# A change to a kernel

A Trainium2 kernel in raw Bass. Each change is traced through the code before it is run; then its result is given, and at the end why.

## The inputs

From the reference program:

~~~python
kernel_name = 'mk_xattn_ffn_d2_seqx_r4_72b4b3'
~~~

The reference program's inputs, by name, type and shape:

~~~text
x: float32 [8, 256, 256]
ctx_1024: float32 [8, 256, 256]
fside_Bx16xSxS2_0: float32 [8, 16, 256, 256]
mask_Bx1xSxS2_ik1: int32 [8, 1, 256, 256]
L0_xattn_W: float32 [256, 256]
L0_xattn_b: float32 [256]
L0_ffn_weight: float32 [256, 256]
L1_xattn_Wq: float32 [256, 256]
L1_xattn_Wk: float32 [256, 256]
L1_xattn_Wv: float32 [256, 256]
L1_xattn_Wo: float32 [256, 256]
L1_xattn_W1: float32 [1024, 256]
L1_xattn_b1: float32 [1024]
L1_xattn_W2: float32 [256, 1024]
L1_xattn_b2: float32 [256]
L1_xattn_g1: float32 [256]
L1_xattn_be1: float32 [256]
L1_xattn_g2: float32 [256]
L1_xattn_be2: float32 [256]
L1_ffn_Wr: float32 [256, 8]
L1_ffn_W1: float32 [8, 256, 1024]
L1_ffn_b1: float32 [8, 1024]
L1_ffn_W2: float32 [8, 1024, 256]
L1_ffn_b2: float32 [8, 256]
~~~

## The kernel

This version passes the check below. Parts that the changes do not touch are left out, as marked.

~~~python
from contextlib import ExitStack
import numpy as np
import concourse.bass as bass
from concourse import mybir
ALU = mybir.AluOpType
ACT = mybir.ActivationFunctionType
AX_X = mybir.AxisListType.X
F32 = mybir.dt.float32
F32R = mybir.dt.float32r
BF16 = mybir.dt.bfloat16
FP16 = mybir.dt.float16
I32 = mybir.dt.int32
U32 = mybir.dt.uint32
P = 128
NB, SEQ, D = 8, 256, 256
H, DK = 16, 16
QT = SEQ // P
DC = D // P
FF = 1024
FC = FF // P
NTILE = NB * QT
E = 8
CAP = max(4, -(-NB * SEQ * 2 // E))
ST = CAP // P
PAIRS = H // 2
UNITS = QT * PAIRS
# ... lines 27 to 35 left out
GROUP, SLOTS = 4, 4
A, C = "A", "C"
SEGMENTS = ("A0", "A1", "A2", "C0", "A3", "C1", "A4", "C2", "A5", "C3", "A6", "C4", "A7", "C5", "C6", "C7")
PLACE = {(name[0], int(name[1])): g for g, name in enumerate(SEGMENTS)}
ALL_UNITS = len(SEGMENTS) * UNITS
LAST_SLOT = ALL_UNITS + 3 * UNITS
def slots_of(b):
    a, c = PLACE[A, b] * UNITS, PLACE[C, b] * UNITS
    early, late = a - UNITS, c - UNITS
    at = dict(
        ln_a=early + 1 if b < 3 else early - 4, ln_a_apply=early + 2 if b < 3 else early - 3,
        k_a=early, x_biased=early + 3, q_a=early + 5, q_a_low=early + 6, mask=early + 5, va=early + 7,
        oa=a + 19, wa=(a + 20, a + 21), x1=a + 21, ln_b_apply=a + 22, hb=a + 24, had=(a + 25, a + 26),
        quant=(a + 26, a + 27), qi=a + 29, tern=a + 30, yq=a + 30, x2=a + 31,
        k=(late + 1, late + 2), k_high=late + 2, k_low=late + 3, ln_c=late, ln_c_apply=late + 1, xc=late + 3,
        q=(late + 4, late + 5), q_high=late + 5, q_low=late + 6, v=(late + 8, late + 9), v_copy=late + 9, vc=late + 10,
        xq=late + 8 if b == 0 else PLACE[C, b - 1] * UNITS + 24,
        oc=c + 21, wo=(c + 22, c + 23), y=c + 23, ln_f_apply=c + 24, z=c + 26, yb=c + 25,
        f1=tuple(c + 16 + n for n in (12, 13, 14, 15, 16, 17, 18, 19)),
        f1_copy=tuple(c + 16 + n for n in (13, 15, 17, 19)), gelu=c + 37,
        f2=tuple(c + 32 + n for n in (7, 8, 11, 12, 13, 14, 15, 16)),
        y_ffn=c + 48, ln_g=c + 49, g_scale=c + 50, x3=c + 51, ln_r=c + 53, ln_r_apply=c + 56,
# ... lines 58 to 64 stand in the diff
    if b == 4:
        at.update(f2=tuple(c + 32 + n for n in (11, 12, 12, 13, 13, 14, 15, 16)))
    if b == 6:
        at.update(k=(late + 2, late + 2), k_high=late + 2, k_low=late + 3, xc=late + 5, q=(late + 6, late + 6),
                  q_high=late + 6, q_low=late + 7, v=(late + 8, late + 8), v_copy=late + 8, vc=late + 9)
    if b > 4:
        at.update(f2=tuple(c + 32 + n for n in (7, 7, 8, 8, 9, 9, 10, 10)), y_ffn=c + 42, ln_g=c + 42, g_scale=c + 43,
                  x3=c + 44, ln_r=c + 45, ln_r_apply=c + 46, xr=c + 52, logit=c + 53, logit_copy=c + 53)
    if b > 5:
        at.update(gelu=c + 36)
    if b == 7:
        at.update(xr=c + 47, logit=c + 48, logit_copy=c + 48)
    return at
AT = [slots_of(b) for b in range(NB)]
def wait(eng, sem, value):
    if not (isinstance(value, int) and value <= 0):
        eng.wait_ge(sem, value)
def build(nc, a, out):
    with ExitStack() as ctx:
        def sb(name, shape, dt=F32):
            return ctx.enter_context(nc.sbuf_tensor(name, shape, dt))
        def psum(name, shape=(P, 512), dt=F32):
            return ctx.enter_context(nc.psum_tensor(name, list(shape), dt))
        def sem(name):
            return ctx.enter_context(nc.semaphore(name))
        normed_dram = nc.dram_tensor("normed_dram", [NB * SEQ, D], F32).ap()
        parts_dram = nc.dram_tensor("parts_dram", [2, 2, P, DC, SEQ], F32).ap()
        x_all = sb("x_all", [P, NTILE, D])
        neg_max = sb("neg_max", [P, 4, 2])
        o_inv = sb("o_inv", [P, 2, 8, 1])
        q_amax = sb("q_amax", [P, QT])
        q_scale = sb("q_scale", [P, QT])
        q_inv = sb("q_inv", [P, QT])
        logits = sb("logits", [P, NTILE, E])
        w_b_abs = sb("w_b_abs", [P, DC])
        w_b_scale = sb("w_b_scale", [P, DC])
        w_b_half = sb("w_b_half", [P, DC, 2])
        w_b_row = sb("w_b_row", [P, D])
        cols = sb("cols", [P, 2 * DC + FC])
        rows = sb("rows", [P, 4, D])
# ... lines 105 to 110 stand in the diff
        rstd = {k: sb(f"rstd_{k}", [P, QT]) for k in "ABCFGR"}
        nrm_r = sb("nrm_R", [P, QT, D])
        bits = sb("bits", [P, ROUNDS, CANDS * E], I32)
        moe_f32 = sb("moe_f32", [P, 3 * P + ST + 1 + NTILE + 1])
        comp = sb("comp", [P, ST, 5])
        idx = [sb(f"idx{i}", [P, ST], U32) for i in range(4)]
        gate1 = sb("gate_part", [P, ST])
        gate = [sb(f"gate{i}", [P, ST]) for i in range(4)]
        b1e = sb("b1e", [P, E, FC])
        layer_memory = ExitStack()
        def lay(name, shape, dt=F32):
            return layer_memory.enter_context(nc.sbuf_tensor(name, shape, dt))
        bias_t = lay("bias_t", [P, SLOTS, GROUP, SEQ])
        ctxT = {k: lay(f"ctxT_{k}", [P, DC, SEQ]) for k in (A, C)}
        v_raw = {k: lay(f"v_raw_{k}", [P, QT, D]) for k in (A, C)}
        v_rest = lay("v_rest", [P, QT, D])
        v_parts = [lay(f"v_parts_{k}", [P, QT, H, VW], BF16) for k in range(2)]
        mask_int = lay("mask_int", [P, QT, SEQ], I32)
        mask_add = lay("mask_add", [P, QT, SEQ])
        part_h, part_l = lay("part_h", [P, DC, SEQ], F32R), lay("part_l", [P, DC, SEQ], F32R)
        q_stack, k_stack = {}, {}
        q_stack[0] = lay("q_stack_0", [P, 2, 4, DC, SEQ], F32R)
        k_stack[0] = lay("k_stack_0", [P, 4, DC, SEQ], F32R)
        q_stack[1] = lay("q_stack_1", [P, 2, 4, DC, SEQ], F32R)
# ... lines 135 to 190 left out
        early = sb("early", [P, NTILE, E])
# ... lines 192 to 194 left out
        slot = sb("slot", [P, NTILE, E])
# ... lines 196 to 215 left out
        ps_o = [psum(f"ps_o{i}") for i in range(2)]
        ps_m = [psum(f"ps_m{i}") for i in range(2)]
        ld = {n: sem(f"ld_{n}") for n in ("x0", "x1", "x", "w_b", "rows", "w", "const", "ctxT_A", "ctxT_C", "v_A", "mask",
                                          "bias0", "bias1", "bias2", "bias3", "k_stack", "q_stack", "w1e", "w2e", "b2e", "moe_const")}
        scores_ready = sem("scores_ready")
        neg_ready = sem("neg_ready")
        exp_ready = sem("exp_ready")
        pt_ready = sem("pt_ready")
        hi_ready = sem("hi_ready")
        lo_ready = sem("lo_ready")
        pv_done = sem("pv_done")
        o_copied = sem("o_copied")
        o_add1 = sem("o_add1")
        o_add2 = sem("o_add2")
        o_inv_ready = sem("o_inv_ready")
        o_ready = sem("o_ready")
        ln_bn = {k: sem(f"ln_{k}_bn") for k in "ABCFGR"}
        ln_stats = {k: sem(f"ln_{k}_stats") for k in "ABCFGR"}
        ln_eps = {k: sem(f"ln_{k}_eps") for k in "ABCFGR"}
        ln_rstd = {k: sem(f"ln_{k}_rstd") for k in "ABCFGR"}
# ... lines 236 to 242 stand in the diff
            "k_out", "v_out", "v_copied", "vc_step", "vc_ready",
            "xc_T", "xc_T_copied", "q_out", "xq_kept",
            "oc_T", "oc_T_copied", "wo_out", "y_ready", "yb_ready",
            "z_T", "z_T_copied", "f1_out", "f1_copied", "gelu_done", "f2_out", "yf_ready",
            "g_scaled", "g_added", "x3_ready", "xr_T", "xr_T_copied", "logit_out", "logit_ready",
            "stored_x", "stored_n", "const_done", "wb_step", "wb_T", "wb_copied",
            "q_capped", "rt_step", "rt_exp", "rank_step", "rank_count", "sel_out", "slot_out", "slots_ready",
            "onehot_ready", "comp_out", "comp_copied", "idx_ready", "gate_step", "gate_ready",
            "gathered", "xg_T", "xT_c0", "xT_ready", "w1_out", "w1_used", "act_done", "hid_ready", "w2_out", "y_added",
            "w1_hi", "w1_lo", "w2_hi", "w2_lo", "xT_hi",
            "y_gated", "scattered", "flag_ready",
        )}
        S = sems
        def wait_apart(eng, *counts):
            counts = [(x, v if isinstance(v, int) else eng.to_reg(v)) for x, v in counts]
            eng.wait_ge(ld["const"], 16 * N_CONST)
            for x, v in counts:
                wait(eng, x, v)
        def pe_transposes(bank, src, idn, last_sem):
            for c in range(DC):
# ... lines 263 to 283 left out
        def norm_c(b):
            return nrm["A"] if b == NB - 1 else nrm["C"]
# ... lines 286 to 289 left out
        def segment(U):
            g, u = divmod(U, UNITS)
            return SEGMENTS[g][0], int(SEGMENTS[g][1]), g, u
        def pe_scores(pe, U):
            kind, b, g, u = segment(U)
            qt = u // PAIRS
            if u == 0:
                pe.wait_ge(ld["k_stack"], (g + 1) * (16 * K_LOADS))
                pe.wait_ge(ld["q_stack"], (g + 1) * (16 * Q_LOADS))
            wait(pe, neg_ready, U - 1)
            for i, h in enumerate(unit_heads(u)):
                c, j = divmod(h // 2, 4)
                ins = nc.tensor.matmul(ps_s[U % 2][:, i * SEQ:(i + 1) * SEQ],
                                       q_stack[g % 2][:, h % 2, j, c, qt * P:(qt + 1) * P],
                                       k_stack[g % 2][:, j, c, :], start=True, stop=True)
            ins.then_inc(scores_ready, 1)
        def pe_prob_transposes(pe, U):
            pe.wait_ge(exp_ready, U + 1)
            wait(pe, lo_ready, U - 1)
            for i in range(2):
                for kb in range(QT):
                    ins = nc.tensor.matmul(ps_t[U % 2][:, (i * QT + kb) * P:(i * QT + kb + 1) * P],
                                           probs[:, U % 2, i, kb * P:(kb + 1) * P], ident[:, :],
                                           start=True, stop=True, is_transpose=True)
            ins.then_inc(pt_ready, 1)
        def pe_values(pe, U):
# ... lines 316 to 319 left out
            if u == 0:
                pe.wait_ge(S["va_ready"] if kind == A else S["vc_ready"], b + 1)
# ... lines 322 to 334 left out
        def pe_prepare_a(pe, t, b):
            if t == AT[b]["q_a"]:
                pe.wait_ge(ln_done["A"], b + 1)
                if b == 1:
                    pe.wait_ge(S["wb_copied"], 2)
                if b > 0:
                    pe.wait_ge(S["part_l"], part_number(A, b, "k"))
# ... lines 342 to 345 left out
                pe_transposes(ps_m[1], nrm["A"], ident, S["qa_T"])
        def pe_rest(pe, t, b):
            at = AT[b]
            if t == at["oa"]:
                wait(pe, o_ready, PLACE[A, b] * 4 + 4)
# ... lines 351 to 353 left out
                if b == 1:
                    pe.wait_ge(S["part_l"], part_number(C, 0, "k") + 1)
# ... lines 356 to 359 left out
                if b == 7:
                    pe.wait_ge(S["part_l"], part_number(C, 6, "k") + 1)
                pe_transposes(ps_m[0], attn, ident, S["oa_T"])
# ... lines 363 to 369 left out
            if t == at["hb"]:
                pe.wait_ge(ln_done["B"], b + 1)
                pe_transposes(ps_m[0], nrm["B"], ident, S["hb_T"])
# ... lines 373 to 379 left out
            if t == at["qi"]:
                pe.wait_ge(S["q_int_ready"], b + 1)
                for c in range(DC):
                    for n in range(QT):
                        ins = nc.tensor.matmul(ps_m0_bf16(c * QT + n), q_int[:, n, c * P:(c + 1) * P],
                                               ident_b[:, :], start=True, stop=True, is_transpose=True)
# ... lines 386 to 390 left out
        def pe_prepare_c(pe, t, b):
            at = AT[b]
            for n in range(2):
                if t == at["k"][n]:
# ... lines 395 to 402 left out
                    ins = pe_features(ps_m[0], ctxT[C], w_k, n)
                    if n == 1:
                        ins.then_inc(S["k_out"], 1)
            if t == at["xc"]:
                pe.wait_ge(ln_done["C"], b + 1)
                if b < 2:
                    pe.wait_ge(S["part_l"], part_number(A, b + 2, "q") + 1)
# ... lines 410 to 413 left out
                pe_transposes(ps_m[1], norm_c(b), ident, S["xc_T"])
# ... lines 415 to 421 left out
            for n in range(2):
                if t == at["v"][n]:
                    if n == 0:
                        pe.wait_ge(S["part_l"], part_number(C, b, "q") + 1)
                    ins = pe_tokens(ps_m[1], ctxT[C], w_v, n)
                    if n == 1:
                        ins.then_inc(S["v_out"], 1)
        def pe_finish(pe, t, b):
            at = AT[b]
            if t == at["oc"]:
                wait(pe, o_ready, PLACE[C, b] * 4 + 4)
                if b == 5:
                    pe.wait_ge(S["part_l"], part_number(C, 7, "k") + 1)
                if b < 5:
                    pe.wait_ge(S["part_l"], part_number(C, b + 1, "k") + 1)
                if b > 5:
                    pe.wait_ge(S["f1_copied"], 4 * b - 1)
                pe_transposes(ps_m[0], attn, ident, S["oc_T"])
# ... lines 440 to 446 left out
            if t == at["z"]:
                pe.wait_ge(ln_done["F"], b + 1)
                pe_transposes(ps_m[0], nrm["F"], ident, S["z_T"])
# ... lines 450 to 470 left out
            for n in range(FC):
                if t == at["f2"][n]:
                    if n == 0:
                        pe.wait_ge(S["gelu_done"], b + 1)
                        if b < 4:
                            pe.wait_ge(S["part_l"], part_number(A, b + 4, "q") + 1)
# ... lines 477 to 486 left out
            if t == at["xr"]:
# ... lines 488 to 494 left out
                pe_transposes(ps_m[1], nrm["R"], ident, S["xr_T"])
# ... lines 496 to 504 left out
        def pe_layers(pe):
            for t in range(-UNITS, LAST_SLOT):
# ... lines 507 to 516 left out
                for b in range(NB):
# ... lines 518 to 529 left out
        nrm_used = {"A": S["qa_T"], "B": S["hb_T"], "C": S["xc_T"], "F": S["z_T"], "G": S["x3_ready"], "R": S["xr_T"]}
        def ve_ln_apply(ve, k, b, src, dst=None):
# ... lines 532 to 534 left out
            for t in range(QT):
                ins = nc.vector.tensor_scalar(dst[:, t, :], src(t), mv[k][:, t, 0:1], rstd[k][:, t:t + 1],
                                              ALU.subtract, ALU.mult)
            ins.then_inc(ln_done[k], 1)
        def xtile(b):
            return lambda t: x_all[:, 2 * b + t, :]
        def xpair(b):
            return x_all[:, 2 * b:2 * b + 2, :]
        def tokens(bank):
            return bank[:, :].rearrange("p (t d) -> p t d", t=QT)
        def ve_neg_scores(ve, U):
            kind, b, g, u = segment(U)
            qt = u // PAIRS
            slot, round_ = u // 2 % SLOTS, u // 2 // SLOTS
            if u == 0 and kind == A:
                ve.wait_ge(S["mask_ready"], b + 1)
            if u % 2 == 0 and kind == C:
                ve.wait_ge(ld[f"bias{slot}"], b * 32 + 16 * (round_ + 1))
            wait(ve, exp_ready, U - 3)
            ve.wait_ge(scores_ready, U + 1)
            for i, h in enumerate(unit_heads(u)):
                add = mask_of(b)[:, qt, :] if kind == A else bias_t[:, slot, h % GROUP, :]
                ins = nc.vector.tensor_tensor_reduce(neg[:, U % 4, i, :], ps_s[U % 2][:, i * SEQ:(i + 1) * SEQ], add,
                                                     -1.0, 3.0e38, ALU.add, ALU.min, neg_max[:, U % 4, i:i + 1])
            ins.then_inc(neg_ready, 1)
        def ve_low_part(ve, U):
            wait(ve, pv_done, U - 3)
            ve.wait_ge(hi_ready, U + 1)
            nc.vector.tensor_tensor(p_lo[:, U % 4, :], ps_t[U % 2][:, :], p_hi[:, U % 4, :],
                                    ALU.subtract).then_inc(lo_ready, 1)
        def ve_part_low(ve, n, src, scale):
            wait(ve, S["out_l"], n * 16)
            ve.wait_ge(S["part_h"], n + 1)
            nc.vector.scalar_tensor_tensor(flat(part_l), src, scale, flat(part_h).bitcast(F32),
                                           ALU.mult, ALU.subtract).then_inc(S["part_l"], 1)
        def ve_prepare_a(ve, t, b):
            at = AT[b]
# ... lines 572 to 577 stand in the diff
                ve_part_low(ve, part_number(A, b, "q"), ps_m[1][:, :], DK ** -0.5)
        def ve_rest(ve, t, b):
            at = AT[b]
            if t == at["x1"]:
                ve.wait_ge(S["x_biased"], b + 1)
                ve.wait_ge(S["wa_out"], b + 1)
                nc.vector.tensor_tensor(xpair(b), tokens(ps_m[0]), xpair(b), ALU.add).then_inc(S["x1_ready"], 1)
                ve.wait_ge(S["x1_ready"], b + 1)
                ve_ln_stats(ve, "B", b, xtile(b))
            if t == at["ln_b_apply"]:
                ve_ln_apply(ve, "B", b, xtile(b))
            if t == at["quant"][0]:
                step = b * 4
                ve.wait_ge(S["had_out"], b + 1)
                nc.vector.tensor_reduce(q_amax[:, :], tokens(ps_m[0]), AX_X,
                                        ALU.max, apply_absolute_value=True).then_inc(S["q_step"], 1)
                ve.wait_ge(S["q_step"], step + 1)
                nc.vector.tensor_scalar(q_scale[:, :], q_amax[:, :], 1e-5, 1.0 / 7.0,
                                        ALU.max, ALU.mult).then_inc(S["q_step"], 1)
                ve.wait_ge(S["q_step"], step + 2)
                nc.vector.reciprocal(q_inv[:, :], q_scale[:, :]).then_inc(S["q_step"], 1)
# ... lines 599 to 618 left out
        def ve_prepare_c(ve, t, b):
# ... lines 620 to 623 left out
            if t == at["ln_c_apply"]:
                if b == NB - 1:
                    ve.wait_ge(S["qa_T"], NB)
# ... lines 627 to 669 left out
        def ve_layers(ve):
            for t in range(-UNITS, LAST_SLOT):
# ... lines 672 to 682 left out
                for b in range(NB):
# ... lines 684 to 686 left out
                for b in range(NB):
# ... lines 688 to 695 left out
        def ac_high_part(ac, U):
            wait(ac, pv_done, U - 3)
            ac.wait_ge(pt_ready, U + 1)
            nc.scalar.activation(p_hi[:, U % 4, :], ps_t[U % 2][:, :], ACT.Copy).then_inc(hi_ready, 1)
        def ac_part_high(ac, n, src, scale):
            wait(ac, S["part_l"], n)
            wait(ac, S["out_h"], n * 16)
            nc.scalar.activation(flat(part_h), src, ACT.Copy, scale=scale).then_inc(S["part_h"], 1)
        def ac_prepare_a(ac, t, b):
            at = AT[b]
            if t == at["k_a"]:
                ac.wait_ge(ld["ctxT_A"], b * 16 + 16)
                ac_part_high(ac, part_number(A, b, "k"), flat(ctxT[A]), 1.0)
            if t == at["q_a"]:
                ac.wait_ge(S["qa_T"], b + 1)
                ac_part_high(ac, part_number(A, b, "q"), ps_m[1][:, :], DK ** -0.5)
# ... lines 712 to 771 left out
        def ac_layers(ac):
            for t in range(-UNITS, LAST_SLOT):
# ... lines 774 to 782 left out
                for b in range(NB):
# ... lines 784 to 790 left out
            po.wait_ge(ln_eps[k], b + 1)
            nc.gpsimd.tensor_tensor(rstd[k][:, :], var_eps[k][:, :], half_neg[:, :], ALU.pow).then_inc(ln_rstd[k], 1)
        def po_split_values(po, k, b, n, step_sem, ready_sem):
            raw = v_raw[k][:, :, :].rearrange("p t (h d) -> p t h d", h=H)
            rest = v_rest[:, :, :].rearrange("p t (h d) -> p t h d", h=H)
            part = [v_parts[PLACE[k, b] % 2][:, :, :, i * DK:(i + 1) * DK] for i in range(3)]
            if n > 0:
                po.wait_ge(step_sem, 4 * b + n)
            for t in range(QT):
                if n == 0:
                    ins = nc.gpsimd.tensor_copy(part[0][:, t], raw[:, t])
                if n == 1:
                    ins = nc.gpsimd.tensor_tensor(rest[:, t], raw[:, t], part[0][:, t], ALU.subtract)
                if n == 2:
                    ins = nc.gpsimd.tensor_copy(part[1][:, t], rest[:, t])
                if n == 3:
                    ins = nc.gpsimd.tensor_tensor(raw[:, t], rest[:, t], part[1][:, t], ALU.subtract)
                if n == 4:
                    ins = nc.gpsimd.tensor_copy(part[2][:, t], raw[:, t])
            ins.then_inc(step_sem if n < 4 else ready_sem, 1)
        def po_prepare_a(po, t, b):
# ... lines 812 to 818 stand in the diff
                nc.gpsimd.tensor_tensor(part_l[:, :, :], ctxT[A][:, :, :], part_h[:, :, :].bitcast(F32),
                                        ALU.subtract).then_inc(S["part_l"], 1)
            if t == at["x_biased"]:
                po.wait_ge(ld["rows"], 16 * 4)
                po.wait_ge(ln_done["A"], b + 1)
                nc.gpsimd.tensor_tensor(xpair(b), xpair(b), rows[:, 0:1, :].to_broadcast([P, QT, D]),
                                        ALU.add).then_inc(S["x_biased"], 1)
            if t == at["mask"]:
                po.wait_ge(ld["mask"], b * 16 + 16)
                wait(po, neg_ready, 0 if b < 2 else PLACE[A, 0 if b == 2 else b - 1] * UNITS + UNITS)
                nc.gpsimd.tensor_scalar(mask_of(b)[:, :, :], mask_int[:, :, :], 0, MASKED,
                                        ALU.is_equal, ALU.mult).then_inc(S["mask_ready"], 1)
            for n in range(5):
                if t == at["va"] + n:
                    if n == 0:
                        po.wait_ge(ld["v_A"], b * 16 + 16)
                        wait(po, pv_done, max(PLACE[A, b] - 1, 0) * UNITS)
                    po_split_values(po, A, b, n, S["va_step"], S["va_ready"])
        def po_rest(po, t, b):
            at = AT[b]
            if t == at["x1"]:
# ... lines 840 to 843 left out
        def po_prepare_c(po, t, b):
# ... lines 845 to 851 left out
            for n in range(5):
                if t == at["vc"] + n:
                    if n == 0:
                        po.wait_ge(S["v_copied"], b + 1)
                        po.wait_ge(pv_done, (PLACE[C, b] - 1) * UNITS)
# ... lines 857 to 879 left out
        def po_o_normalise(po, half):
# ... lines 881 to 883 left out
            nc.gpsimd.tensor_tensor(o_sum[:, i, :, :], o_raw[:, i, :, 0:DK], o_raw[:, i, :, DK:2 * DK],
                                    ALU.add).then_inc(o_add1, 1)
            po.wait_ge(o_add1, half + 1)
            nc.gpsimd.tensor_tensor(o_sum[:, i, :, :], o_sum[:, i, :, :], o_raw[:, i, :, 2 * DK:3 * DK],
                                    ALU.add).then_inc(o_add2, 1)
            po.wait_ge(o_add2, half + 1)
            po.wait_ge(o_inv_ready, half + 1)
            if j == 0 and g > 0:
                before = SEGMENTS[g - 1]
                po.wait_ge(S["oa_T"] if before[0] == A else S["oc_T"], int(before[1]) + 1)
            dst = attn[:, qt, i * P:(i + 1) * P].rearrange("p (h d) -> p h d", h=8)
            nc.gpsimd.tensor_tensor(dst, o_sum[:, i, :, :], o_inv[:, i, :, :].to_broadcast([P, 8, DK]),
                                    ALU.mult).then_inc(o_ready, 1)
        def po_layers(po):
            for t in range(-UNITS, LAST_SLOT):
                if half_at(t) is not None:
                    po_o_normalise(po, half_at(t))
                if t == 0:
                    po_zero_stack(po)
                for b in range(NB):
                    po_prepare_a(po, t, b)
# ... lines 905 to 914 stand in the diff
                ins.then_inc(S["wb_step"], 1)
# ... lines 916 to 921 stand in the diff
                step(nc.vector.tensor_scalar(w_b_half[:, :, 0], w_b_scale[:, :], 0.5, None, ALU.mult))
                step(nc.vector.tensor_scalar(w_b_half[:, :, 1], w_b_scale[:, :], -0.5, None, ALU.mult))
            if s == 1:
                for c in range(DC):
                    step(nc.vector.tensor_scalar(w_b_pos[:, c, :], w_b[:, c, :], w_b_half[:, c, 0:1], None, ALU.is_gt))
                    step(nc.vector.tensor_scalar(w_b_negv[:, c, :], w_b[:, c, :], w_b_half[:, c, 1:2], None, ALU.is_lt))
            if s == 2:
                for c in range(DC):
                    step(nc.vector.tensor_copy(w_b_bc[:, c, :], w_b_scale[:, c:c + 1].to_broadcast([P, P])))
                step(nc.vector.tensor_tensor(w_b_tern[:, :, :], w_b_pos[:, :, :], w_b_negv[:, :, :], ALU.subtract))
        N_START = 11
        def pe_start(pe, s):
            if s != 3:
                return
            pe.wait_ge(S["wb_step"], N_START)
            wait(pe, S["part_l"], 2)
            pe_transposes(ps_m[0], w_b_tern, ident, S["wb_T"])
            for c in range(DC):
                ins = nc.tensor.matmul(ps_m[1][:, c * P:(c + 1) * P], w_b_bc[:, c, :], ident[:, :],
                                       start=True, stop=True)
            ins.then_inc(S["wb_T"], 1)
        def ac_start(ac, s):
            if s != 3:
                return
            ac.wait_ge(S["wb_T"], 2)
# ... lines 947 to 952 stand in the diff
                    ins = nc.gpsimd.memset(v_parts[k][:, t, :, 3 * DK:VW], 1.0)
            ins.then_inc(S["const_done"], 1)
            po.wait_ge(S["const_done"], 2)
        def po_zero_stack(po):
            nc.gpsimd.memset(q_stack[1][:, :, :, :, :].bitcast(F32), 0.0).then_inc(S["q_zero_1"], 1)
        ps_h = [ps_s[0], ps_s[1], ps_t[0]]
        ps_c = ps_t[1]
        def tok(ap):
            return ap[:, :, :].rearrange("p t e -> p (t e)")
        def every_tile(ap):
            return ap[:, :, :].to_broadcast([P, NTILE, E])
        def every_expert(ap):
            return ap[:, :, :].to_broadcast([P, NTILE, E])
        N_ROUTE = 5 + 6
        def ve_route(ve):
            done = [0]
            def step(ins):
                ins.then_inc(S["rt_step"], 1)
                done[0] += 1
                ve.wait_ge(S["rt_step"], done[0])
            ve.wait_ge(ld["moe_const"], 16 * N_MOE_CONST)
            ve.wait_ge(S["logit_ready"], NB)
            step(nc.vector.tensor_reduce(rt_max[:, :, :], logits[:, :, :], AX_X, ALU.max))
            step(nc.vector.tensor_tensor(rt_shift[:, :, :], logits[:, :, :], every_expert(rt_max), ALU.subtract))
# ... lines 977 to 988 left out
            step(nc.vector.tensor_tensor(score_r1[:, :, :], score[:, :, :], info[:, :, :, 2], ALU.subtract))
            step(nc.vector.tensor_copy(info[:, :, :, 3], score_r1[:, :, :]))
            step(nc.vector.tensor_tensor(score_r2[:, :, :], score_r1[:, :, :], info[:, :, :, 3], ALU.subtract))
# ... lines 992 to 1039 left out
        def ve_slots(ve):
# ... lines 1041 to 1052 left out
            step(nc.vector.tensor_tensor(early[:, :, :], ps_m[1][:, 0:P].rearrange("p (t e) -> p t e", e=E),
                                         every_tile(room), ALU.is_lt))
            step(nc.vector.tensor_tensor(tied[:, :, :], early[:, :, :], equal[:, :, :], ALU.mult))
# ... lines 1056 to 1059 left out
            step(nc.vector.tensor_scalar(slot[:, :, :], slot_1[:, :, :], -1.0, None, ALU.add))
            firsts = moe_f32[:, 3 * P:3 * P + ST + 1].rearrange("p (o s) -> p o s", o=1)
            step(nc.vector.tensor_tensor(slot_ge[:, :, :, :].rearrange("p t e s -> p (t e) s"),
                                         slot[:, :, :].rearrange("p t (e o) -> p (t e) o", o=1)
                                         .to_broadcast([P, NTILE * E, ST + 1]),
                                         firsts.to_broadcast([P, NTILE * E, ST + 1]), ALU.is_ge))
            nc.vector.tensor_tensor(in_block[:, :, :, :].rearrange("p t e s -> p (t e) s"),
                                    slot_ge[:, :, :, 0:ST].rearrange("p t e s -> p (t e) s"),
                                    slot_ge[:, :, :, 1:].rearrange("p t e s -> p (t e) s"), ALU.subtract)
            step(nc.vector.tensor_reduce(tok(block_no), slot_ge[:, :, :, 1:ST].rearrange("p t e s -> p (t e) s"),
                                         AX_X, ALU.add))
            nc.vector.scalar_tensor_tensor(tok(place), tok(block_no), -float(P), tok(slot), ALU.mult, ALU.add
# ... lines 1072 to 1100 left out
        def ve_split_tokens(ve, e):
            ve.wait_ge(S["xT_hi"], e + 1)
            for c in range(DC):
                ins = nc.vector.tensor_tensor(xT_l[:, c, :], ps_m[c][:, :], xT_h[:, c, :].bitcast(F32), ALU.subtract)
# ... lines 1105 to 1112 left out
        def ve_expert(ve, e):
            for hc in range(FC):
# ... lines 1115 to 1117 left out
                nc.vector.tensor_tensor(hid_l[:, hc, :], hid_e[:, hc % 4, :], hid_h[:, hc, :].bitcast(F32),
                                        ALU.subtract).then_inc(S["hid_ready"], 1)
# ... lines 1120 to 1133 left out
        def ve_low_w1(ve, e):
            for n in range(4):
                half = slice((n % 2) * 512, (n % 2 + 1) * 512)
                ve.wait_ge(S["w1_hi"], 4 * e + n + 1)
                ins = nc.vector.tensor_tensor(w1_l[:, n // 2, half], w1e[:, n // 2, half],
                                              w1_h[:, n // 2, half].bitcast(F32), ALU.subtract)
# ... lines 1140 to 1148 left out
        def pe_gathered(pe, e):
            pe.wait_ge(S["gathered"], (e + 1) * 16 * ST)
            wait(pe, S["xT_ready"], e)
            for c in range(DC):
                for st in range(ST):
                    ins = nc.tensor.matmul(ps_m[c][:, st * P:(st + 1) * P], xg[:, st, c * P:(c + 1) * P], ident[:, :],
# ... lines 1155 to 1202 left out
        def ac_expert(ac, e):
# ... lines 1204 to 1221 left out
            for i in range(2):
                ac.wait_ge(S["y_added"], 2 * e + i + 1)
                for st in (2 * i, 2 * i + 1):
                    ins = nc.scalar.activation(y_g[:, st, :], y_e[:, st, :], ACT.Copy, scale=gate[e % 4][:, st:st + 1])
# ... lines 1226 to 1234 left out
        def po_low_w1(po, e):
            for n in range(4):
                half = slice((n % 2) * 512, (n % 2 + 1) * 512)
                po.wait_ge(S["w1_hi"], 4 * e + n + 1)
                ins = nc.gpsimd.tensor_tensor(w1_l[:, n // 2, half], w1e[:, n // 2, half],
                                              w1_h[:, n // 2, half].bitcast(F32), ALU.subtract)
            ins.then_inc(S["w1_lo"], 1)
        def po_low_w2(po, e):
            for n in range(4):
                po.wait_ge(S["w2_hi"], 4 * e + n + 1)
                nc.gpsimd.tensor_tensor(w2_l[:, 2 * n:2 * n + 2, :], w2e[:, 2 * n:2 * n + 2, :],
                                        w2_h[:, 2 * n:2 * n + 2, :].bitcast(F32), ALU.subtract).then_inc(S["w2_lo"], 1)
# ... lines 1247 to 1265 left out
        def _(sp):
            def load_a(b):
                if b > 0:
                    sp.wait_ge(S["part_l"], part_number(A, b - 1, "k") + 1)
                sp.dma_start(ctxT[A][:, :, :], a["ctxT"][b]).then_inc(ld["ctxT_A"], 16)
            def load_mask(b):
                wait(sp, S["mask_ready"], b)
                sp.dma_start(mask_int[:, :, :], a["mask"][b]).then_inc(ld["mask"], 16)
            def load_va(b):
                wait(sp, S["va_ready"], b)
                sp.dma_start(v_raw[A][:, :, :], a["ctx"][b]).then_inc(ld["v_A"], 16)
            def load_c(b):
                wait(sp, S["v_out"], b)
                sp.dma_start(ctxT[C][:, :, :], a["ctxT"][b]).then_inc(ld["ctxT_C"], 16)
            def load_bias(b, group):
                slot, round_ = group % SLOTS, group // SLOTS
                if round_ == 1:
                    sp.wait_ge(neg_ready, PLACE[C, b] * UNITS + 2 * slot + 2)
                elif b > 0:
                    sp.wait_ge(neg_ready, PLACE[C, b - 1] * UNITS + UNITS // 2 + 2 * slot + 2)
                qt, quad = divmod(group, H // GROUP)
                sp.dma_start(bias_t[:, slot, :, :], a["bias"][b][:, qt, quad * GROUP:(quad + 1) * GROUP]
                             ).then_inc(ld[f"bias{slot}"], 16)
            def parts_out(kind, b, which):
                n, g = part_number(kind, b, which), PLACE[kind, b]
                if which == "k":
                    wait(sp, ld["k_stack"], g * (16 * K_LOADS))
                else:
                    wait(sp, ld["q_stack"], g * (16 * Q_LOADS))
                sp.wait_ge(S["part_h"], n + 1)
                sp.dma_start(parts_dram["kq".index(which), 0], part_h[:, :, :].bitcast(F32)).then_inc(S["out_h"], 16)
                sp.wait_ge(S["part_l"], n + 1)
                sp.dma_start(parts_dram["kq".index(which), 1], part_l[:, :, :].bitcast(F32)).then_inc(S["out_l"], 16)
            def stack_free(kind, b):
# ... lines 1300 to 1302 left out
                wait(sp, scores_ready, max(g - 1, 0) * UNITS)
            def k_in(kind, b):
                n, buffer = part_number(kind, b, "k"), PLACE[kind, b] % 2
                stack_free(kind, b)
                for i in range(4):
                    if i % 2 == 0:
                        sp.wait_ge(S["out_h" if i == 0 else "out_l"], n * 16 + 16)
                    sp.dma_start(k_stack[buffer][2 * DK * i:2 * DK * (i + 1), :, :, :].bitcast(F32),
                                 parts_dram[0, i // 2].rearrange("(j r) c q -> r j c q", j=4)).then_inc(ld["k_stack"], 16)
            def q_in(kind, b):
                n, buffer = part_number(kind, b, "q"), PLACE[kind, b] % 2
                sp.wait_ge(S[f"q_zero_{buffer}"], 1)
                stack_free(kind, b)
                for i in (0, 2, 1, 3):
                    if i < 2:
                        sp.wait_ge(S["out_h" if i == 0 else "out_l"], n * 16 + 16)
                    for par in range(2):
                        first = 2 * DK * i + DK * par
                        sp.dma_start(q_stack[buffer][first:first + DK, par, :, :, :].bitcast(F32),
                                     parts_dram[1, i % 2].rearrange("(j r) c q -> r j c q", j=4)[DK * par:DK * (par + 1)]
                                     ).then_inc(ld["q_stack"], 16)
            def store_x(f):
                sp.wait_ge(S["x3_ready"], f + 1)
                sp.dma_start(out.rearrange("(b t p) d -> b p t d", p=P, t=QT)[f], xpair(f)).then_inc(S["stored_x"], 16)
            def store_normed(f):
                sp.wait_ge(ln_done["R"], f + 1)
# ... lines 1329 to 1345 stand in the diff
                if t == at["k_low"] + 1:
                    parts_out(C, b, "k")
                    k_in(C, b)
                if t == at["q_low"] + 1:
                    parts_out(C, b, "q")
                    q_in(C, b)
                if t == at["v"][1] + 1 and b + 1 < NB:
                    load_c(b + 1)
            def biases(t, b):
                first = PLACE[C, b] * UNITS
                for slot in range(SLOTS):
                    if b > 0 and t == PLACE[C, b - 1] * UNITS + UNITS // 2 + 2 * slot:
                        load_bias(b, slot)
                    if t == first + 2 * slot:
                        load_bias(b, SLOTS + slot)
            def stores(t, b):
                at = AT[b]
                if t == at["x3"] + 1:
                    store_x(b)
                if t == at["ln_r_apply"] + 1:
                    store_normed(b)
            def slot(t):
                for b in range(NB):
                    prepare_c(t, b)
                    prepare_a(t, b)
                    biases(t, b)
                    stores(t, b)
            sp.dma_start(x_all[:, 0:QT, :], a["x"][0]).then_inc(ld["x0"], 16)
# ... lines 1374 to 1387 stand in the diff
            for t in range(0, UNITS):
                slot(t)
                if t == 8:
                    sp.dma_start(x_all[:, 2 * QT:NTILE, :].rearrange("p (b t) d -> p b t d", t=QT),
                                 a["x"][2:NB].rearrange("b p t d -> p b t d")).then_inc(ld["x"], 16)
                    for dst, src in ((w_o, "w_o"), (w_1, "w_1"), (w_2, "w_2"), (w_r, "w_r")):
                        sp.dma_start(dst[:, :, :], a[src]).then_inc(ld["w"], 16)
                    for group in range(SLOTS):
                        load_bias(0, group)
                    for dst, src, n in ((moe_f32, "moe_f32", 2), (bits, "bits", 3), (b1e, "b1e", 3)):
                        sp.dma_start(dst[:, :] if n == 2 else dst[:, :, :], a[src]).then_inc(ld["moe_const"], 16)
            for t in range(UNITS, LAST_SLOT):
                slot(t)
            sp.wait_ge(S["logit_ready"], NB)
            sp.dma_start(w1e[:, :, :], a["w1e"][0]).then_inc(ld["w1e"], 16)
            sp.dma_start(w2e[:, :, :], a["w2e"][0]).then_inc(ld["w2e"], 16)
            for e in range(E):
                sp.dma_start(b2e[:, e, :], a["b2e"][e:e + 1, :].to_broadcast([P, D])).then_inc(ld["b2e"], 16)
            def next_weights(e):
                sp.wait_ge(S["w1_lo"], e + 1)
                sp.dma_start(w1e[:, :, :], a["w1e"][e + 1]).then_inc(ld["w1e"], 16)
                sp.wait_ge(S["w2_lo"], 4 * e + 4)
                sp.dma_start(w2e[:, :, :], a["w2e"][e + 1]).then_inc(ld["w2e"], 16)
            for e in range(E - 1):
                next_weights(e)
            sp.wait_ge(S["stored_x"], 16 * NB)
            sp.wait_ge(S["stored_n"], 16 * NB)
            sp.wait_ge(S["scattered"], 16 * ST * E)
        @block.tensor
        def _(pe):
            pe.wait_ge(ld["const"], 16 * N_CONST)
            pe_layers(pe)
            pe_threshold(pe)
            pe_slots(pe)
            def first():
                pe_compact(pe, 0)
                pe_compact(pe, 1)
                pe_gathered(pe, 0)
            first()
            for e in range(E):
# ... lines 1428 to 1434 stand in the diff
            ve_slots(ve)
            ve.wait_ge(ld["b2e"], 16 * E)
            ve_first(ve)
            for e in range(E):
# ... lines 1439 to 1444 stand in the diff
            ac_first(ac)
            for e in range(E):
# ... lines 1447 to 1453 stand in the diff
            po.wait_ge(S["stored_n"], 16 * NB)
            po_first(po)
            for e in range(E):
                po_expert(po, e)
N_CONST, N_WEIGHTS, N_MOE_CONST = 2, 9, 3
K_LOADS, Q_LOADS = 4, 8
def kernel(**inputs):
    import concourse.bacc as bacc
    from concourse.bass_utils import run_bass_kernel_spmd
    i = {k: np.asarray(v) for k, v in inputs.items()}
    part = np.arange(P)
    arrays = {
        "x": i["x"],
        "ctx": i["ctx_1024"],
        "ctxT": i["ctx_1024"].transpose(0, 2, 1),
        "bias": i["fside_Bx16xSxS2_0"],
        "mask": i["mask_Bx1xSxS2_ik1"][:, 0],
        "w_a": i["L0_xattn_W"].T,
        "had": hadamard(D),
        "w_b": i["L0_ffn_weight"],
        "w_q": i["L1_xattn_Wq"].T, "w_k": i["L1_xattn_Wk"].T, "w_v": i["L1_xattn_Wv"].T, "w_o": i["L1_xattn_Wo"].T,
# ... lines 1475 to 1481 left out
        "ident": np.eye(P, dtype=np.float32),
# ... lines 1483 to 1491 left out
    out = nc.dram_tensor("out", [NB * SEQ, D], F32, kind="ExternalOutput").ap()
# ... lines 1493 to 1495 left out
    a["mask"] = a["mask"].rearrange(tokens, p=P)
    a["ctxT"] = a["ctxT"].rearrange("b (c p) s -> b p c s", p=P)
# ... lines 1498 to 1504 left out
    return r.results[0]["out"].reshape(NB, SEQ, D)
# ... lines 1506 to 1510 left out
~~~

## The check

Each version is built for the chip and then run in the instruction-level simulator with its race detector on. The run must end, and the outputs must be finite and agree with the reference within bounds. A version can fail by a data race, a semaphore race, a deadlock, NaN or inf, wrong values, a read of memory that it has not written, or a refusal by the build. The simulator fills memory that was never written with NaN and refuses most reads of bytes that still belong to an earlier tile. The race detector takes semaphore waits and drains, with what follows from them, as order. Queue order serves between TensorE's matmuls and transposes, except in the row-tile case below; on another engine it does not order a compute instruction's write after an earlier compute instruction's read, whatever the distance. It also counts as data races, when nothing orders them, two engines on one PSUM bank and 32-partition quadrant, reads included; two matmuls from different row tiles of one tiling mode into one bank and quadrant; and two Pool instructions in which different Q7 cores both read or both write the same 16 partitions, the cores being counted from each operand's start partition. A wait on an engine's compute instruction covers its earlier compute instructions. Most reads of SBUF or PSUM bytes last written under another tensor's name are refused, padding included.

## Change 1, to the kernel above

~~~diff
--- before.py
+++ after.py
@@ -58,7 +58,7 @@
         xr=c + 58, logit=c + 59, logit_copy=c + 59,
     )
     if b == 0:
-        at.update(ln_a=early, ln_a_apply=early + 1)
+        at.update(ln_a=early, ln_a_apply=early + 1, x_biased=early + 15, mask=early + 3, va=early + 4)
     if b in (1, 7):
         at.update(oa=a + 20, wa=(a + 21, a + 22), x1=a + 22, ln_b_apply=a + 23, hb=a + 25, had=(a + 26, a + 27),
                   quant=(a + 27, a + 28), qi=a + 30, tern=a + 31, yq=a + 31, x2=a + 32)
@@ -105,6 +105,7 @@
         ident = sb("ident", [P, P])
         ident_b = sb("ident_b", [P, P], BF16)
         half_neg = sb("half_neg", [P, QT])
+        warm = sb("warm", [P, 2])
         st6 = {k: sb(f"st6_{k}", [P, QT, 6]) for k in "ABCFGR"}
         mv = {k: sb(f"mv_{k}", [P, QT, 2]) for k in "ABCFGR"}
         var_eps = {k: sb(f"var_eps_{k}", [P, QT]) for k in "ABCFGR"}
@@ -236,7 +237,7 @@
         ln_done = {k: sem(f"ln_{k}_done") for k in "ABCFGR"}
         sems = {n: sem(n) for n in (
             "part_h", "part_l", "out_h", "out_l", "q_zero_0", "q_zero_1",
-            "x_biased", "qa_T", "mask_ready", "va_step", "va_ready",
+            "warm_set", "x_biased", "qa_T", "mask_ready", "va_step", "va_ready",
             "oa_T", "oa_T_copied", "wa_out", "x1_ready",
             "hb_T", "hb_T_copied", "had_out", "q_step", "q_int_ready", "q_int_T", "q_int_T_copied",
             "tern_out", "yq_ready", "x2_ready",
@@ -572,6 +573,10 @@
             if t == at["ln_a"]:
                 ve.wait_ge(ld[f"x{b}" if b < 2 else "x"], 16)
                 ve_ln_stats(ve, "A", b, xtile(b))
+            if t == at["k_a"] and b == 0:
+                ve.wait_ge(S["part_h"], 1)
+                nc.vector.tensor_tensor(part_l[:, :, :], ctxT[A][:, :, :], part_h[:, :, :].bitcast(F32),
+                                        ALU.subtract).then_inc(S["part_l"], 1)
             if t == at["ln_a_apply"]:
                 ve_ln_apply(ve, "A", b, xtile(b))
             if t == at["q_a_low"]:
@@ -812,7 +817,7 @@
             at = AT[b]
             if t == at["ln_a"]:
                 po_rstd(po, "A", b)
-            if t == at["k_a"]:
+            if t == at["k_a"] and b > 0:
                 n = part_number(A, b, "k")
                 wait(po, S["out_l"], n * 16)
                 po.wait_ge(S["part_h"], n + 1)
@@ -905,10 +910,6 @@
                     po_rest(po, t, b)
                     po_prepare_c(po, t, b)
                     po_finish(po, t, b)
-        def ve_constants(ve):
-            nc.vector.memset(q_stack[0][:, :, :, :, :].bitcast(F32), 0.0).then_inc(S["q_zero_0"], 1)
-            ve.wait_ge(ld["const"], 16 * N_CONST)
-            nc.vector.tensor_copy(ident_b[:, :], ident[:, :])
         def ve_start(ve, s):
             done = [(0, 4, 8)[s] if s < 3 else None]
             def step(ins):
@@ -916,6 +917,8 @@
                 done[0] += 1
                 ve.wait_ge(S["wb_step"], done[0])
             if s == 0:
+                ve.wait_ge(ld["const"], 16 * N_CONST)
+                nc.vector.tensor_copy(ident_b[:, :], ident[:, :])
                 ve.wait_ge(ld["w_b"], 16)
                 step(nc.vector.tensor_reduce(w_b_abs[:, :], w_b[:, :, :], AX_X, ALU.add, apply_absolute_value=True))
                 step(nc.vector.tensor_scalar(w_b_scale[:, :], w_b_abs[:, :], 1.0 / D, 1e-5, ALU.mult, ALU.max))
@@ -947,6 +950,7 @@
             nc.scalar.copy(w_b_ternT[:, :, :].rearrange("p c q -> p (c q)"), ps_m[0][:, :]).then_inc(S["wb_copied"], 1)
             nc.scalar.copy(w_b_row[:, :], ps_m[1][:, 0:D]).then_inc(S["wb_copied"], 1)
         def po_start(po):
+            nc.gpsimd.memset(q_stack[0][:, :, :, :, :].bitcast(F32), 0.0).then_inc(S["q_zero_0"], 1)
             nc.gpsimd.memset(half_neg[:, :], -0.5).then_inc(S["const_done"], 1)
             for k in range(2):
                 for t in range(QT):
@@ -1329,17 +1333,17 @@
                 sp.dma_start(normed_dram.rearrange("(b t p) d -> b p t d", p=P, t=QT)[f], nrm["R"][:, :, :]).then_inc(S["stored_n"], 16)
             def prepare_a(t, b):
                 at = AT[b]
-                if t == at["k_a"] + 1:
+                if b > 0 and t == at["k_a"] + 1:
                     parts_out(A, b, "k")
                     k_in(A, b)
                     if b + 1 < NB:
                         load_a(b + 1)
-                if t == at["q_a"] + 2:
+                if b > 0 and t == at["q_a"] + 2:
                     parts_out(A, b, "q")
                     q_in(A, b)
-                if t == at["mask"] + 2 and b + 1 < NB:
+                if t == max(at["mask"] + 2, 0) and b + 1 < NB:
                     load_mask(b + 1)
-                if t == at["va"] + 5 and b + 1 < NB:
+                if t == max(at["va"] + 5, 0) and b + 1 < NB:
                     load_va(b + 1)
             def prepare_c(t, b):
                 at = AT[b]
@@ -1374,14 +1378,17 @@
             load_a(0)
             for dst, src in ((cols, "cols"), (ident, "ident")):
                 sp.dma_start(dst[:, :], a[src]).then_inc(ld["const"], 16)
+            parts_out(A, 0, "k")
             load_mask(0)
             load_va(0)
+            k_in(A, 0)
+            parts_out(A, 0, "q")
+            load_a(1)
             sp.dma_start(w_b[:, :, :], a["w_b"]).then_inc(ld["w_b"], 16)
+            q_in(A, 0)
+            sp.dma_start(x_all[:, QT:2 * QT, :], a["x"][1]).then_inc(ld["x1"], 16)
             for n in range(4):
                 sp.dma_start(rows[:, n, :], a["rows"][n:n + 1, :].to_broadcast([P, D])).then_inc(ld["rows"], 16)
-            sp.dma_start(x_all[:, QT:2 * QT, :], a["x"][1]).then_inc(ld["x1"], 16)
-            for t in range(-UNITS, 0):
-                slot(t)
             for dst, src in ((w_a, "w_a"), (had, "had"), (w_k, "w_k"), (w_v, "w_v"), (w_q, "w_q")):
                 sp.dma_start(dst[:, :, :], a[src]).then_inc(ld["w"], 16)
             load_c(0)
@@ -1428,7 +1435,7 @@
                 pe_expert(pe, e)
         @block.vector
         def _(ve):
-            ve_constants(ve)
+            nc.vector.memset(warm[:, 0:1], 0.0).then_inc(S["warm_set"], 1)
             ve_layers(ve)
             ve_route(ve)
             ve_threshold(ve)
@@ -1439,6 +1446,8 @@
                 ve_expert(ve, e)
         @block.scalar
         def _(ac):
+            ac.wait_ge(S["warm_set"], 1)
+            nc.scalar.activation(warm[:, 1:2], warm[:, 0:1], ACT.Copy)
             ac.wait_ge(ld["const"], 16 * N_CONST)
             ac_layers(ac)
             ac_route(ac)
@@ -1447,7 +1456,6 @@
                 ac_expert(ac, e)
         @block.gpsimd
         def _(po):
-            po.wait_ge(ld["const"], 16 * N_CONST)
             po_start(po)
             po_layers(po)
             po.wait_ge(S["stored_x"], 16 * NB)
~~~

### Trace

1. The diff in order.
 - `slots_of(0)`: `x_biased` -13 to -1, `mask` -11 to -13, `va` -9 to -12.
 - New `warm` [P,2] and semaphore `warm_set`.
 - VE computes `part_l` for A0's k.
 - Pool computes it only for b > 0.
 - `ve_constants` goes: its `q_stack[0]` memset moves to `po_start`, its `ident_b` copy to `ve_start(0)`.
 - SP: A0's `parts_out`, `k_in`, `q_in` and `load_a(1)` are written out in the preamble. `w_b`, x1 and `rows` come later. The slots for t = -16..-1 are dropped, and mask/va reloads are clamped to t = 0.
 - VE and ACT get a warm-up pair.
 - Pool loses its wait on `const`.

2. Slot numbers. UNITS = 2*8 = 16. For b=0, a=0 and early=-16: `ln_a` -16, `k_a` -16, `ln_a_apply` -15, mask -13, va -12..-8, `q_a` -11, `q_a_low` -10, `x_biased` -1. For b=1, early=0, so k_a=0, ln_a=1, x_biased=3, mask=5, q_a=5, va=7. C0 has late=32.
 Did the dropped SP slots hold anything else? Stores, biases and `prepare_c` all fall at positive t. A0's k at -15, q at -9, mask reload at -11 (new numbering) and va reload at -7 are the only ones. The first two are in the preamble. `max(..., 0)` puts the last two at t=0. For b≥1 the clamp changes nothing (mask 7, va 12 for b=1). Nothing is lost or issued twice.

3. Can `parts_out(A, 0, "k")` finish? It waits `part_h` ≥ 1 and `part_l` ≥ 1. ACT gives the first at t=-16 after `warm_set`, `const` (32, both DMAs issued earlier) and `ctxT_A` 16 (issued by `load_a(0)`). `warm_set` comes from VE's first instruction, which waits for nothing. VE at t=-16 waits x0, takes the stats, then waits `part_h` 1 and increments `part_l`. All loads needed precede this point in SP's order, so it closes.

4. Is the new VE subtraction legal and ordered? It reads `ctxT[A]` without its own DMA wait. `ve.wait_ge(S["part_h"], 1)` follows from ACT's copy, and ACT had waited `ld["ctxT_A"]` 16, so the load is ordered. `part_h` is ordered by the same wait. Both SBUF inputs start at partition 0, and F32R output from VE already occurs in `ve_part_low`. `out_l` for n=0 would be a wait for 0. The overwrite by `load_a(1)` waits `part_l` ≥ 1, which covers VE's read and, through it, ACT's.

5. Does `part_l` now mix increments? n=0 comes from VE, n=1 from VE at -10, n=2 from Pool at t=0. Pool's third waits `part_h` 3, and ACT's third waits `part_l` 2. Each increment therefore follows the previous one, with no ambiguous wait.

6. The q half. PE at -11 waits `ln_done["A"]` 1. That needs `rstd`, hence Pool at t=-16: `po_start`, then `ln_eps`. Pool no longer waits `const`, but `po_start` only does memsets and waits `const_done` 2, so `half_neg` is written first. ACT's q part waits `part_l` 1 and `out_h` 16, the latter from the completed first DMA. VE's low part waits `out_l` 16 and `part_h` 2. SP waits `part_h` 2 and `part_l` 2. Pool meanwhile runs mask (-13) and va (-12), whose loads SP issues before `k_in`. No circle in the printed lines.

7. Suspicion: `w_b` is now issued after `parts_out(A, 0, "q")`, which needs VE at t=-10. If `ve_start(0)`, with `ve.wait_ge(ld["w_b"], 16)`, stood before `q_a_low` in VE's stream, VE and SP would wait for ever. The call lies in left-out lines 672 to 682. The printed lines only bear on the place indirectly: the work is split in s=0..3, `pe_start` at s=3 waits `part_l` 2, and PE itself first waits for its result at b=1's `q_a`, t=5. These are consistent with s being t=0..3, where `w_b` causes no cycle. The printed lines show no cycle; the location itself is unseen.

8. `ident_b`. Its copy now stands behind `ld["const"]` 32 inside s=0, followed by `wb_step` increments on VE. PE waits `wb_step` 11 in `pe_start`, before the first `ident_b` read at `qi` = 29. A wait on VE's later instruction covers the copy. Count of steps: 2+2, 4, 2+1 = 11, equal to N_START.

9. `q_stack[0]` zeroing on Pool. `q_in(A, 0)` waits `q_zero_0` ≥ 1 and the memset is Pool's first instruction. The zeros are ready before the DMA rows land. The memset writes SBUF, which Pool may do, and is partition-aligned with no second Pool writer of those bytes. PE reads after `q_stack` 128, which the eight DMAs give only after that wait.

10. Parts in DRAM and shared counters. `k_in` reads `parts_dram[0]` after `out_h` and `out_l` 16. The second increments of both come only from the later `parts_out(A, 0, "q")`. ACT's wait for `out_h` 16 precedes `part_h` 2, which that DMA needs. VE's wait for `out_l` 16 precedes `part_l` 2 likewise. `ctxT_A` reaches 32 only after `part_l` 1, later than ACT's wait for 16.

11. Late `x_biased`. Pool at -1 waits `rows` 64 and `ln_done["A"]` 1. SP issues rows after `q_in`, which needs Pool only through the first memset, so no cycle. VE's norm reads of `xpair(0)` are covered by `ln_done`. The consumer at t=21 waits `x_biased` 1. The increments stay in order (-1, then 3).

12. Reloads at t=0. `load_mask(1)` waits `mask_ready` 1, given at -13. `load_va(1)` waits `va_ready` 1, given at -8. Pool needs the new ones at 5 and 7. Its t=0 part wait is fed by ACT's k of A1, whose `ctxT_A` 32 was issued in the preamble and whose `out_h`/`out_l` 32 come from `parts_out(A, 0, "q")`. x1 is in the preamble too, before VE's wait at t=1.

13. Warm-up. `warm[:, 0:1]` is written by VE and read by ACT after `warm_set` 1. Column 1 is read by nobody. Growth is 8 bytes plus any padding, so no sum is taken. Semaphores: 21 + 12 + 30 + 92 = 155 of the 256 on the core, of which some are reserved.

14. Weighing. The riskiest new access is VE's read of `ctxT[A]`, closed by `ve.wait_ge(S["part_h"], 1)`. The riskiest order is `w_b` behind `part_l` 2, which becomes a deadlock only if the unseen call of `ve_start(0)` lies before t=-10. The stage numbering points to t=0. The forecast is that the version passes, with a deadlock as the remaining risk.

Verdict before the run: it passes the check (chance of passing: 85 in 100).

### Result

The version passed the check. It also gave the right result on a Trainium2 chip.

## Why change 1 passed

A near version read memory that it had not written, or went out of bounds:

~~~text
RuntimeError: Attempt to read data for sbuf tensor warm (id: 22) accessed memory that's uninitialized
~~~

From that version to this one:

~~~diff
--- before.py
+++ after.py
@@ -238,5 +238,5 @@
         sems = {n: sem(n) for n in (
             "part_h", "part_l", "out_h", "out_l", "q_zero_0", "q_zero_1",
-            "x_biased", "qa_T", "mask_ready", "va_step", "va_ready",
+            "warm_set", "x_biased", "qa_T", "mask_ready", "va_step", "va_ready",
             "oa_T", "oa_T_copied", "wa_out", "x1_ready",
             "hb_T", "hb_T_copied", "had_out", "q_step", "q_int_ready", "q_int_T", "q_int_T_copied",
@@ -1436,4 +1436,5 @@
         @block.vector
         def _(ve):
+            nc.vector.memset(warm[:, 0:1], 0.0).then_inc(S["warm_set"], 1)
             ve_layers(ve)
             ve_route(ve)
@@ -1446,4 +1447,5 @@
         @block.scalar
         def _(ac):
+            ac.wait_ge(S["warm_set"], 1)
             nc.scalar.activation(warm[:, 1:2], warm[:, 0:1], ACT.Copy)
             ac.wait_ge(ld["const"], 16 * N_CONST)
~~~

The place that breaks most easily is the new warm-up on ScalarE: `nc.scalar.activation(warm[:, 1:2], warm[:, 0:1], ACT.Copy)`. No DMA fills `warm`, and no other instruction writes column 0. Two lines keep the read sound. The Vector stream opens with `nc.vector.memset(warm[:, 0:1], 0.0).then_inc(S["warm_set"], 1)`, and ScalarE stands behind `ac.wait_ge(S["warm_set"], 1)`. The memset waits for nothing, so the wait always ends.

The near version has the activation but lacks the memset, the wait and the semaphore name. Its message names `warm` as "uninitialized", which is exactly that read. The deciding rule is the check's: most reads of memory the version has not written are refused, this activation's among them. With the memset but no wait, nothing would order the two engines (not run).

Another new access is the Vector subtraction for A0's k. It reads `ctxT[A]` without its own DMA wait. `ve.wait_ge(S["part_h"], 1)` covers it, because ScalarE increments `part_h` only after `ac.wait_ge(ld["ctxT_A"], b * 16 + 16)`. The reload by `load_a(1)` comes after `parts_out(A, 0, "k")`, which waits for `part_l` 1, so it cannot overtake the read.

The trace in hindsight. Step 13 closed the warm-up that the near version broke, and steps 3 and 4 closed the moved subtraction.

Step 11 is false in "needs Pool only through the first memset". `q_in(A, 0)` follows `parts_out(A, 0, "q")`, which waits for `part_h` 2. That needs `qa_T` 1, `ln_done["A"]` 1, and so Pool's `ln_rstd` increment at t=-16. This comes before Pool's wait for `rows` at -1, so there is still no cycle.

Step 7 guessed where `ve_start(0)` is called, in left-out lines. The pass settles that `w_b` behind `part_l` 2 makes no deadlock, but not the slot of the call. Step 5 took n=2 from a `part_number` that is not printed.

The semaphore count of 155 and the `wb_step` count of 11 recount correctly.

To carry over. When a change adds a warm-up instruction on a fresh buffer, find the write of exactly the bytes it reads and the wait that orders the two engines. When a computation moves to another engine without its own load wait, follow its semaphore back to the engine that did wait for the load.
